# Attention softmax denominators: exponentiated score tiles summed by accumulating DMA before the ones-matmul, with the weight-tile buffering and value-product code reworked

A Trainium2 kernel in Tile, reviewed for correctness before it was run.

## The reference

~~~python
import numpy as np
import jax
import jax.numpy as jnp
def _softmax(x, axis=-1):
    return jax.nn.softmax(x, axis=axis)
def _gelu(x):
    return jax.nn.gelu(x, approximate=True)
def _silu(x):
    return jax.nn.silu(x)
def _sigmoid(x):
    return jax.nn.sigmoid(x)
def _layernorm(x, axis=-1, eps=1e-05):
    m = jnp.mean(x, axis=axis, keepdims=True)
    v = jnp.var(x, axis=axis, keepdims=True)
    return (x - m) / jnp.sqrt(v + eps)
def _scatter_add(tgt, idx, src, axis=0):
    return tgt.at[idx].add(src)
def _segment_sum(src, seg, n):
    return jax.ops.segment_sum(src, seg, n)
kernel_name = 'mk_sandwich_d1_jaxref_r4_4a7449'
def setup_inputs(seed: int=0):
    np.random.seed(seed)
    _w = jnp.asarray
    def _L0_attn_setup():
        import jax, jax.numpy as jnp
        import numpy as np
        import math
        HIDDEN = 512
        NUM_HEADS = 16
        HEAD_SIZE = HIDDEN // NUM_HEADS
        BATCH = 2
        SEQ = 512
        key = jax.random.key(seed)
        k_x, k_wq, k_bq, k_wo, k_bo = jax.random.split(key, 5)
        scale_in = 1.0 / math.sqrt(HIDDEN)
        return {'x': jax.random.normal(k_x, (BATCH, SEQ, HIDDEN), dtype=jnp.float32), 'Wqkv': jax.random.normal(k_wq, (HIDDEN, 3 * HIDDEN), dtype=jnp.float32) * scale_in, 'bqkv': jax.random.normal(k_bq, (3 * HIDDEN,), dtype=jnp.float32) * 0.01, 'Wo': jax.random.normal(k_wo, (HIDDEN, HIDDEN), dtype=jnp.float32) * scale_in, 'bo': jax.random.normal(k_bo, (HIDDEN,), dtype=jnp.float32) * 0.01}
    _L0_attn_in = _L0_attn_setup()
    def _L0_ffn_setup():
        import jax, jax.numpy as jnp
        import numpy as np
        ZERO_POINT = 128.0
        def _dequant(wq, scale):
            return (wq.astype(jnp.float32) - ZERO_POINT) * scale[:, None]
        key = jax.random.key(seed)
        ks = jax.random.split(key, 7)
        H, I = (512, 2048)
        B, S = (2, 512)
        hidden_state = jax.random.normal(ks[0], (B, S, H), dtype=jnp.float32)
        gate_w = jax.random.randint(ks[1], (I, H), 0, 64, dtype=jnp.int32)
        up_w = jax.random.randint(ks[2], (I, H), 0, 64, dtype=jnp.int32)
        down_w = jax.random.randint(ks[3], (H, I), 0, 64, dtype=jnp.int32)
        gate_scale = jax.random.uniform(ks[4], (I,), dtype=jnp.float32) * 0.02
        up_scale = jax.random.uniform(ks[5], (I,), dtype=jnp.float32) * 0.02
        down_scale = jax.random.uniform(ks[6], (H,), dtype=jnp.float32) * 0.02
        return {'hidden_state': hidden_state, 'gate_w': gate_w, 'gate_scale': gate_scale, 'up_w': up_w, 'up_scale': up_scale, 'down_w': down_w, 'down_scale': down_scale}
    _L0_ffn_in = _L0_ffn_setup()
    _d = {'L0_attn_x': _L0_attn_in['x'], 'L0_attn_Wqkv': _L0_attn_in['Wqkv'], 'L0_attn_bqkv': _L0_attn_in['bqkv'], 'L0_attn_Wo': _L0_attn_in['Wo'], 'L0_attn_bo': _L0_attn_in['bo'], 'L0_ffn_gate_w': _L0_ffn_in['gate_w'], 'L0_ffn_gate_scale': _L0_ffn_in['gate_scale'], 'L0_ffn_up_w': _L0_ffn_in['up_w'], 'L0_ffn_up_scale': _L0_ffn_in['up_scale'], 'L0_ffn_down_w': _L0_ffn_in['down_w'], 'L0_ffn_down_scale': _L0_ffn_in['down_scale']}
    _x0 = _d['L0_attn_x']
    _d['L0_attn_x'] = jax.random.normal(jax.random.fold_in(jax.random.key(seed), 1), (4, 1024, 512), dtype=_x0.dtype)
    del _x0
    return _d
def reference(L0_attn_x, L0_attn_Wqkv, L0_attn_bqkv, L0_attn_Wo, L0_attn_bo, L0_ffn_gate_w, L0_ffn_gate_scale, L0_ffn_up_w, L0_ffn_up_scale, L0_ffn_down_w, L0_ffn_down_scale):
    def _L0_attn_ref(x, Wqkv, bqkv, Wo, bo):
        import jax, jax.numpy as jnp
        import numpy as np
        import math
        HIDDEN = 512
        NUM_HEADS = 16
        HEAD_SIZE = HIDDEN // NUM_HEADS
        BATCH = 2
        SEQ = 512
        b, s, _ = x.shape
        kqv = x @ Wqkv + bqkv
        kqv = kqv.reshape(b, s, 3, NUM_HEADS, HEAD_SIZE)
        q = kqv[:, :, 0]
        k = kqv[:, :, 1]
        v = kqv[:, :, 2]
        scores = jnp.einsum('bsnh,btnh->bnst', k, q) / math.sqrt(HEAD_SIZE)
        ones = jnp.ones_like(scores)
        scores = jnp.triu(scores) + -10000.0 * jnp.tril(ones, k=-1)
        attn = jax.nn.softmax(scores, axis=2)
        out = jnp.einsum('bnkq,bknh->bqnh', attn, v)
        out = out.reshape(b, s, NUM_HEADS * HEAD_SIZE)
        return out @ Wo + bo
    def _L0_ffn_ref(hidden_state, gate_w, gate_scale, up_w, up_scale, down_w, down_scale):
        import jax, jax.numpy as jnp
        import numpy as np
        ZERO_POINT = 128.0
        def _dequant(wq, scale):
            return (wq.astype(jnp.float32) - ZERO_POINT) * scale[:, None]
        Wg = _dequant(gate_w, gate_scale)
        Wu = _dequant(up_w, up_scale)
        Wd = _dequant(down_w, down_scale)
        g = jnp.einsum('bsh,ih->bsi', hidden_state, Wg)
        u = jnp.einsum('bsh,ih->bsi', hidden_state, Wu)
        h = jax.nn.silu(g) * u
        return jnp.einsum('bsi,hi->bsh', h, Wd)
    x = L0_attn_x
    x = x + _layernorm(_L0_attn_ref(_layernorm(x, axis=-1), L0_attn_Wqkv, L0_attn_bqkv, L0_attn_Wo, L0_attn_bo), axis=-1)
    x = x + _layernorm(_L0_ffn_ref(_layernorm(x, axis=-1), L0_ffn_gate_w, L0_ffn_gate_scale, L0_ffn_up_w, L0_ffn_up_scale, L0_ffn_down_w, L0_ffn_down_scale), axis=-1)
    return x
_drawn_inputs = setup_inputs
def setup_inputs(seed=0):
    import zlib
    import numpy as np
    out = dict(_drawn_inputs(seed))
    spreads = {}
    factors = {}
    for name, (base, spread) in spreads.items():
        noise = np.random.default_rng([zlib.crc32(name.encode()), seed]).standard_normal(out[name].shape)
        drawn = base * np.exp(spread * noise) if base else spread * noise
        out[name] = jnp.asarray(drawn.astype(out[name].dtype))
    for name, factor in factors.items():
        out[name] = (out[name] * factor).astype(out[name].dtype)
    return out
~~~

## The kernel before

This version passed the check below.

~~~python
import math
from contextlib import ExitStack
import concourse.bass as bass
import concourse.tile as tile
from concourse import mybir
from concourse.bass import ts
from concourse.masks import make_identity
from concourse._compat import with_exitstack
F32 = mybir.dt.float32
F32R = mybir.dt.float32r
BF16 = mybir.dt.bfloat16
I32 = mybir.dt.int32
AF = mybir.ActivationFunctionType
ALU = mybir.AluOpType
AX = mybir.AxisListType
P = 128
MASKED = -10000.0
ZERO_POINT = 128.0
EPS = 1e-5
EXACT = 4096.0 - ZERO_POINT
@with_exitstack
def tile_attn_ffn_sandwich(
    ctx: ExitStack,
    tc: tile.TileContext,
    x: bass.AP,
    wqkv: bass.AP,
    bqkv: bass.AP,
    wo: bass.AP,
    bo: bass.AP,
    gate_wt: bass.AP,
    gate_s: bass.AP,
    up_wt: bass.AP,
    up_s: bass.AP,
    down_wt: bass.AP,
    down_s: bass.AP,
    out: bass.AP,
):
    nc = tc.nc
    B, S, H = x.shape
    I = gate_wt.shape[1]
    HC = H // P
    D = 32
    HPB = P // D
    NJ = S // P
    NT = B * NJ
    IC = I // P
    GT = 4
    RSQ = 1.0 / math.sqrt(D)
    IB = 256
    pre = {}
    keep = ctx.enter_context(tc.tile_pool(name="keep", bufs=1))
    dram = ctx.enter_context(
        tc.tile_pool(name="between", bufs=1, space=bass.MemoryType.DRAM)
    )
    x2 = dram.tile([B, S, H], F32, tag="x2", name="x2")
    ident = keep.tile([P, P], F32, tag="ident", name="ident")
    make_identity(nc, ident)
    minus_half = keep.tile([P, 1], F32, tag="minus_half", name="minus_half")
    nc.gpsimd.memset(minus_half, -0.5)
    def mean_rstd(pool, tiles, name):
        n = len(tiles)
        mv = pool.tile([P, n, 2], F32, tag="mv", name=f"mv_{name}")
        for i, t in enumerate(tiles):
            st = pool.tile([P, 6], F32, tag="st", name=f"st_{name}_{i}")
            nc.vector.bn_stats(st, t)
            nc.vector.bn_aggr(mv[:, i, :], st)
        rs = pool.tile([P, n], F32, tag="rs", name=f"rs_{name}")
        nc.gpsimd.tensor_scalar_add(rs, mv[:, :, 1], EPS)
        nc.gpsimd.tensor_tensor(
            mv[:, :, 1], rs, minus_half.to_broadcast((P, n)), ALU.pow
        )
        return mv
    def normalized(dst, src, mv, i):
        nc.vector.tensor_scalar(
            dst, src, mv[:, i, 0:1], mv[:, i, 1:2], ALU.subtract, ALU.mult
        )
    with ExitStack() as actx:
        pctx = actx.enter_context(ExitStack())
        wproj = pctx.enter_context(tc.tile_pool(name="a_proj", bufs=1))
        pxn = pctx.enter_context(tc.tile_pool(name="a_xn", bufs=2))
        def right(name, bufs):
            return actx.enter_context(tc.tile_pool(name=name, bufs=bufs, side="right"))
        e1, e2, e3, p4 = right("a_e1", 1), right("a_e2", 2), right("a_e3", 3), right("a_4", 4)
        cpool = right("a_w", 1)
        p1, p2, p3 = right("a_1", 1), right("a_2", 2), right("a_3", 3)
        ppt = right("a_pt", 5)
        ps_st = actx.enter_context(
            tc.tile_pool(name="a_st", bufs=1, space=bass.MemoryType.PSUM)
        )
        ps_big = actx.enter_context(
            tc.tile_pool(name="a_big", bufs=2, space=bass.MemoryType.PSUM)
        )
        ps_acc = actx.enter_context(
            tc.tile_pool(name="a_acc", bufs=1, space=bass.MemoryType.PSUM)
        )
        wsrc = wqkv.rearrange("(c p) n -> p c n", p=P)
        w_in = {}
        def load_w(hb, parts):
            for which in parts:
                t = wproj.tile([P, HC, P], F32, tag=f"w{which}{hb}", name=f"w{which}{hb}")
                o = which * H + hb * P
                nc.scalar.dma_start(t, wsrc[:, :, o : o + P])
                w_in[which, hb] = t
        wo_sb = cpool.tile([P, HC, H], F32, tag="wo", name="wo_sb")
        b_sb = cpool.tile([P, 3 * HC], F32, tag="b_in", name="b_sb")
        bo_sb = e1.tile([P, H], F32, tag="bo", name="bo_sb")
        nc.scalar.dma_start(b_sb, bqkv)
        load_w(0, range(2))
        rest = [lambda: load_w(0, [2])]
        for hb in range(1, HC):
            rest += [lambda hb=hb, k=k: load_w(hb, [k]) for k in range(3)]
        rest += [
            lambda: nc.scalar.dma_start(wo_sb, wo.rearrange("(c p) n -> p c n", p=P)),
            lambda: nc.scalar.dma_start(bo_sb, bo.to_broadcast((P, H))),
        ]
        bq_sb = cpool.tile([P, HC], F32, tag="bq", name="bq_sb")
        nc.vector.tensor_scalar_mul(bq_sb, b_sb[:, :HC], RSQ)
        ident_bf = cpool.tile([P, P], BF16, tag="ident_bf", name="ident_bf")
        nc.vector.tensor_copy(ident_bf, ident)
        bound = cpool.tile([P, P], F32, tag="bound", name="bound")
        nc.gpsimd.memset(bound, 3.0e38)
        nc.gpsimd.affine_select(
            out=bound, in_=bound, compare_op=ALU.is_ge, fill=MASKED, base=0,
            pattern=[[-1, P]], channel_multiplier=1,
        )
        zero = cpool.tile([P, 1], F32, tag="zero", name="zero")
        nc.gpsimd.memset(zero, 0.0)
        masked = cpool.tile([P, 1], F32, tag="masked", name="masked")
        nc.gpsimd.memset(masked, MASKED)
        ones = cpool.tile([P, D], F32, tag="ones", name="ones")
        nc.gpsimd.memset(ones, 1.0)
        ones_bf = cpool.tile([P, P], BF16, tag="ones_bf", name="ones_bf")
        nc.gpsimd.memset(ones_bf, 1.0)
        sel = cpool.tile([P, P], BF16, tag="sel", name="sel")
        nc.gpsimd.memset(sel, 0.0)
        for h in range(HPB):
            nc.gpsimd.memset(sel[h * D : h * D + 3, h * D : (h + 1) * D], 1.0)
        behind = e1.tile([P, S], F32, tag="behind", name="behind")
        nc.gpsimd.iota(
            behind, pattern=[[-1, S]], base=S - 1, channel_multiplier=0,
            allow_small_or_imprecise_dtypes=True,
        )
        least = [
            cpool.tile([P, 4, HPB], F32, tag=f"least{g}", name=f"least{g}")
            for g in range(S // 512)
        ]
        for g, t in enumerate(least):
            nc.gpsimd.memset(t, -MASKED)
        nc.gpsimd.affine_select(
            out=least[-1], in_=least[-1], compare_op=ALU.is_gt, fill=3.0e38,
            base=4 * P - 1, pattern=[[-P, 4], [0, HPB]], channel_multiplier=-1,
        )
        wide = [
            cpool.tile([P, 4, HPB, D], BF16, tag=f"wide{k}", name=f"wide{k}")
            for k in range(2)
        ]
        for t in wide:
            nc.gpsimd.memset(t, 0.0)
        blocks = [
            src[r * P : (r + 1) * P, k * 512 : (k + 1) * 512]
            for src in (gate_wt, up_wt, down_wt)
            for r in range(src.shape[0] // P)
            for k in range(src.shape[1] // 512)
        ]
        fits = keep.tile([1, 1], I32, tag="fits", name="fits")
        greatest = keep.tile([P, len(blocks)], F32, tag="greatest", name="greatest")
        actx.enter_context(
            tc.manual_schedule(
                engines={
                    mybir.EngineType.PE, mybir.EngineType.Activation,
                    mybir.EngineType.DVE, mybir.EngineType.Pool, mybir.EngineType.SP,
                }
            )
        )
        G = S // 512
        steps = [(b, hb, g) for b in range(B) for hb in range(HC) for g in range(G)]
        at = {}
        n_periods = 0
        for step in steps:
            at[step] = n_periods
            n_periods += 4 * (step[2] + 1)
        LEAD = 12
        state = {}
        later = []
        def by_columns(out, pairs):
            for c, (lhsT, rhs) in enumerate(pairs):
                for k in range(P // D):
                    nc.tensor.matmul(
                        out[k * D : (k + 1) * D, :],
                        lhsT=lhsT[:, k * D : (k + 1) * D],
                        rhs=rhs,
                        start=(c == 0),
                        stop=(c == len(pairs) - 1),
                    )
        def maxima(step, jj, k, halves, alone=False):
            b, hb, g = step
            if ("nm", step) not in state:
                state["nm", step] = e3.tile(
                    [P, 2, 4, HPB], F32, tag="nm", name=f"nm_{b}_{hb}_{g}"
                )
            nm = state["nm", step]
            qT, kT = state["q", b, hb], state["k", b, hb]
            j = 4 * g + jj
            n = min((j + 1) * P - 512 * k, 512)
            for u in halves:
                pool, tag = (ps_st, "st") if alone and u else (ps_big, "big")
                sc = pool.tile(
                    [P, 2, 512], F32, tag=tag,
                    name=f"sc_{b}_{hb}_{j}_{k}_{u}",
                )
                for h in (2 * u, 2 * u + 1):
                    nc.tensor.matmul(
                        sc[:, h % 2, :n],
                        lhsT=qT[h * D : (h + 1) * D, ts(j, P)],
                        rhs=kT[h * D : (h + 1) * D, 512 * k : 512 * k + n],
                        start=True,
                        stop=True,
                    )
                if k == g:
                    nc.vector.tensor_tensor(
                        sc[:, :, n - P : n], sc[:, :, n - P : n],
                        bound.unsqueeze(1).to_broadcast((P, 2, P)), ALU.min,
                    )
                nc.vector.tensor_reduce(
                    nm[:, k, jj, 2 * u : 2 * u + 2], sc[:, :, :n], AX.X, ALU.max, negate=True
                )
        def shift_parts(step):
            g = step[2]
            nm = state["nm", step]
            m = nm[:, 0]
            if g:
                nc.vector.tensor_tensor(m, m, nm[:, 1], ALU.min)
            nc.vector.tensor_tensor(m, m, least[g], ALU.min)
            w = wide[g % 2]
            nc.vector.tensor_copy(w[:, :, :, 0], m)
            nc.vector.tensor_tensor(m, m, w[:, :, :, 0], ALU.subtract)
            nc.vector.tensor_copy(w[:, :, :, 1], m)
            nc.vector.tensor_tensor(w[:, :, :, 2], m, w[:, :, :, 1], ALU.subtract)
        def shift_rows(step):
            b, hb, g = step
            w = wide[g % 2]
            pm = ps_big.tile([P, 4, P], BF16, tag="big", name=f"pm_{b}_{hb}_{g}")
            for jj in range(4):
                nc.tensor.transpose(
                    pm[:, jj, :], w[:, jj].rearrange("p h d -> p (h d)"), ident_bf
                )
            mT = p3.tile([P, 512], BF16, tag="mT", name=f"mT_{b}_{hb}_{g}")
            nc.scalar.copy(mT, pm.rearrange("p j n -> p (j n)"))
            state["mT", step] = mT
        def masked_part(step):
            b, hb, g = step
            mT, vl = state["mT", step], state["vl", b, hb]
            pb = ps_big.tile([P, 512], F32, tag="big", name=f"pb_{b}_{hb}_{g}")
            nc.tensor.matmul(pb, lhsT=sel, rhs=mT, start=True, stop=True)
            t1 = e2.tile([P, 512], F32, tag="t1", name=f"t1_{b}_{hb}_{g}")
            nc.scalar.activation(t1, pb, AF.Exp, bias=masked)
            t2 = e2.tile([P, 512], F32, tag="t2", name=f"t2_{b}_{hb}_{g}")
            def counts():
                if g == G - 1:
                    nc.gpsimd.memset(t1[:, 511:512], 0.0)
                nc.gpsimd.tensor_tensor(t2, behind[:, ts(g, 512)], t1, ALU.mult)
            def sums():
                nc.gpsimd.tensor_tensor(t1, t1, vl[:, 512 * g + 1 : 512 * g + 513], ALU.mult)
            later.extend((counts, sums))
            state["extra", step] = t1, t2
        def weights(step, c, halves):
            b, hb, g = step
            qT, kT, mT = state["q", b, hb], state["k", b, hb], state["mT", step]
            q0 = max(c * P, 512 * g)
            n = 512 * (g + 1) - q0
            st = {}
            for u in halves:
                pool, tag = (ps_big, "big") if u and len(halves) > 1 else (ps_st, "st")
                st[u] = pool.tile([P, 2, 512], F32, tag=tag, name=f"st_{b}_{hb}_{g}_{c}_{u}")
            heads = [h for u in halves for h in (2 * u, 2 * u + 1)]
            for h in heads:
                nc.tensor.matmul(
                    st[h // 2][:, h % 2, :n],
                    lhsT=ones_bf[h * D : h * D + 3, :],
                    rhs=mT[h * D : h * D + 3, 512 - n :],
                    start=True,
                    stop=False,
                )
            for h in heads:
                nc.tensor.matmul(
                    st[h // 2][:, h % 2, :n],
                    lhsT=kT[h * D : (h + 1) * D, ts(c, P)],
                    rhs=qT[h * D : (h + 1) * D, q0 : q0 + n],
                    start=False,
                    stop=True,
                )
            for u in halves:
                pT = ppt.tile([P, 2, 512], F32, tag="pT", name=f"pT_{b}_{hb}_{g}_{c}_{u}")
                nc.scalar.activation(pT[:, :, :n], st[u][:, :, :n], AF.Exp)
                if c >= 4 * g:
                    nc.gpsimd.affine_select(
                        out=pT[:, :, :P], in_=pT[:, :, :P], compare_op=ALU.is_ge, fill=0.0,
                        base=0, pattern=[[0, 2], [1, P]], channel_multiplier=-1,
                    )
                state["pT", step, c, u] = pT
        def values(step, c):
            b, hb, g = step
            v = state["vt", b, hb]
            n = 512 * (g + 1) - max(c * P, 512 * g)
            first, last = c == 0, c == 4 * g + 3
            if first:
                for t in ("po", "pd"):
                    state[t] = ps_acc.tile([P, 512], F32, tag=t, name=f"{t}_{b}_{hb}_{g}")
            pT = [state.pop(("pT", step, c, u)) for u in range(2)]
            for t in ("po", "pd"):
                for h in range(HPB):
                    nc.tensor.matmul(
                        state[t][h * D : (h + 1) * D, 512 - n :],
                        lhsT=v[:, c, h * D : (h + 1) * D] if t == "po" else ones,
                        rhs=pT[h // 2][:, h % 2, :n],
                        start=first,
                        stop=last,
                    )
        def finish(step):
            b, hb, g = step
            if g == 0:
                state["o", b, hb] = p2.tile(
                    [P, S], F32, tag=f"o{hb}", name=f"o_{b}_{hb}"
                )
            o = state["o", b, hb]
            t1, t2 = state.pop(("extra", step))
            nc.vector.tensor_tensor(t2, state["pd"], t2, ALU.add)
            nc.vector.tensor_tensor(t1, state["po"], t1, ALU.add)
            def divide(k):
                nc.vector.reciprocal(t2[:, ts(k, P)], t2[:, ts(k, P)])
                nc.gpsimd.tensor_tensor(
                    o[:, ts(4 * g + k, P)], t1[:, ts(k, P)], t2[:, ts(k, P)], ALU.mult
                )
            for k in range(4):
                later.append(lambda k=k: divide(k))
        def ln_load(b, j):
            xr = e3.tile([P, H], F32, tag="xr", name=f"xr_{b}_{j}")
            nc.sync.dma_start(xr, x[b, j * P : (j + 1) * P, :])
            state["xr", b, j] = xr
        def ln_stats(b, j):
            state["mv", b, j] = mean_rstd(p4, [state["xr", b, j]], f"a{b}_{j}")
        def ln_norm(b, j):
            xn = e2.tile([P, H], F32, tag="xn", name=f"xn_{b}_{j}")
            normalized(xn, state.pop(("xr", b, j)), state.pop(("mv", b, j)), 0)
            state["xn", b, j] = xn
        def ln_turn(b, j):
            if j == 0:
                state["xnT", b] = pxn.tile([P, HC, S], F32, tag="xnT", name=f"xnT_{b}")
            xn = state.pop(("xn", b, j))
            pt = ps_big.tile([P, HC, P], F32, tag="big", name=f"xt_{b}_{j}")
            for c in range(HC):
                nc.tensor.transpose(pt[:, c, :], xn[:, ts(c, P)], ident)
            nc.scalar.copy(state["xnT", b][:, :, ts(j, P)], pt)
        def project(b, hb, which, q):
            xnT = state["xnT", b]
            name = "qkv"[which], b, hb
            if name not in state:
                state[name] = (p3 if which < 2 else p1).tile(
                    [P, S], F32, tag=f"in{which}", name=f"in_{b}_{hb}_{which}"
                )
            pq = ps_big.tile([P, 256], F32, tag="big", name=f"pq_{b}_{hb}_{which}_{q}")
            by_columns(pq, [(w_in[which, hb][:, c, :], xnT[:, c, ts(q, 256)]) for c in range(HC)])
            t = state[name][:, ts(q, 256)]
            if which == 0:
                nc.scalar.activation(t, pq, AF.Identity, bias=bq_sb[:, hb : hb + 1], scale=RSQ)
            else:
                bias = b_sb[:, which * HC + hb : which * HC + hb + 1]
                nc.scalar.activation(t, pq, AF.Identity, bias=bias)
        def turn_v(b, hb, half):
            if half == 0:
                state["vt", b, hb] = p2.tile([P, NJ, P], F32, tag="vt", name=f"vt_{b}_{hb}")
            vT = state["v", b, hb]
            pv = ps_big.tile([P, 4, P], F32, tag="big", name=f"pv_{b}_{hb}_{half}")
            for i in range(4):
                nc.tensor.transpose(pv[:, i, :], vT[:, ts(4 * half + i, P)], ident)
            nc.vector.tensor_copy(state["vt", b, hb][:, 4 * half : 4 * half + 4, :], pv)
        def later_v(b, hb):
            vl = e2.tile([P, S + 1], F32, tag="vl", name=f"vl_{b}_{hb}")
            state["vl", b, hb] = vl
            nc.gpsimd.memset(vl[:, S : S + 1], 0.0)
            nc.vector.tensor_tensor_scan(
                vl[:, S - 1 :: -1], state.pop(("v", b, hb))[:, ::-1],
                zero.to_broadcast((P, S)), 0.0, ALU.add, ALU.add,
            )
        def project_out(b, j, half):
            if half == 0:
                xo = e2.tile([P, H], F32, tag="xo", name=f"xo_{b}_{j}")
                nc.sync.dma_start(xo, x[b, j * P : (j + 1) * P, :])
                state["y"] = e2.tile([P, H], F32, tag="y", name=f"y_{b}_{j}"), xo
            y, xo = state["y"]
            py = ps_big.tile([P, 256], F32, tag="big", name=f"py_{b}_{j}_{half}")
            by_columns(
                py, [(state["o", b, c][:, ts(j, P)], wo_sb[:, c, ts(half, 256)]) for c in range(HC)]
            )
            nc.vector.tensor_tensor(y[:, ts(half, 256)], py, bo_sb[:, ts(half, 256)], ALU.add)
            if half == 1:
                state["ymv", b, j] = mean_rstd(p4, [y], f"o{b}_{j}"), y, xo
        def store_out(b, j):
            mv, y, xo = state.pop(("ymv", b, j))
            normalized(y, y, mv, 0)
            nc.gpsimd.tensor_tensor(xo, xo, y, ALU.add)
            nc.sync.dma_start(x2[b, j * P : (j + 1) * P, :], xo)
        def look_load(n):
            if n < len(blocks):
                state["look", n] = e2.tile([P, 512], I32, tag="look", name=f"look_{n}")
                nc.sync.dma_start(state["look", n], blocks[n])
        def look(n):
            nc.vector.tensor_reduce(
                greatest[:, n : n + 1], state.pop(("look", n)), AX.X, ALU.max,
                apply_absolute_value=True,
            )
            look_load(n + 1)
        def ffn_begin():
            pctx.close()
            pool = ctx.enter_context(tc.tile_pool(name="pre", bufs=1))
            tiles = {
                "gs": [P, IC], "us": [P, IC], "ds": [P, H], "rows": [P, GT, H],
                "hi": [P, HC, GT * P], "lo": [P, HC, GT * P],
                "g": [P, HC, IB], "u": [P, HC, IB], "d": [P, IB // P, H],
            }
            for k, shape in tiles.items():
                dtype = F32 if k in ("gs", "us", "ds", "rows") else F32R
                pre[k] = pool.tile(shape, dtype, tag=f"pre_{k}", name=f"pre_{k}")
            raw = actx.enter_context(tc.tile_pool(name="a_raw", bufs=1))
            for i in range(GT):
                nc.sync.dma_start(pre["rows"][:, i, :], x2[0, i * P : (i + 1) * P, :])
            for k, src in (
                ("g", gate_wt.rearrange("(c p) i -> p c i", p=P)[:, :, :IB]),
                ("u", up_wt.rearrange("(c p) i -> p c i", p=P)[:, :, :IB]),
                ("d", down_wt.rearrange("(k p) h -> p k h", p=P)[:, : IB // P, :]),
            ):
                state["raw", k] = raw.tile(tiles[k], I32, tag=f"raw_{k}", name=f"raw_{k}")
                nc.sync.dma_start(state["raw", k], src)
            nc.sync.dma_start(pre["gs"], gate_s)
            nc.sync.dma_start(pre["us"], up_s)
            nc.sync.dma_start(pre["ds"], down_s.to_broadcast((P, H)))
        def ffn_stage(i):
            if i < GT:
                row = pre["rows"][:, i, :]
                xn = e2.tile([P, H], F32, tag="xn", name=f"xn2_{i}")
                normalized(xn, row, mean_rstd(p4, [row], f"f{i}"), 0)
                state["xn2", i] = xn
            if i > 0:
                xn = state.pop(("xn2", i - 1))
                pt = ps_big.tile([P, HC, P], F32, tag="big", name=f"xt2_{i - 1}")
                for c in range(HC):
                    nc.tensor.transpose(pt[:, c, :], xn[:, ts(c, P)], ident)
                hi, lo = (pre[k][:, :, ts(i - 1, P)] for k in ("hi", "lo"))
                nc.scalar.copy(hi, pt)
                nc.vector.tensor_tensor(lo, pt, hi, ALU.subtract)
            if i < 3:
                k = "gud"[i]
                nc.vector.tensor_scalar_add(pre[k], state.pop(("raw", k)), -ZERO_POINT)
        def check_weights():
            pf = ps_big.tile([P, P], F32, tag="big", name="pf")
            most = p4.tile([P, 1], F32, tag="most", name="most")
            nc.vector.tensor_reduce(most, greatest, AX.X, ALU.max)
            nc.tensor.transpose(pf[:1, :], most, ident)
            top = p4.tile([1, 1], F32, tag="top", name="top")
            nc.vector.tensor_reduce(top, pf[:1, :], AX.X, ALU.max)
            nc.vector.tensor_scalar(fits, top, EXACT, None, ALU.is_le)
        FULL = 1.75
        lanes = {k: [] for k in ("qk", "v", "out")}
        whole = {k: [] for k in ("rows", "ln", "turn")}
        emitted = {}
        def put(lane, cost, due, ready, f, *args):
            lane.append((cost, due, ready, f, args))
        def count(what):
            emitted[what] = emitted.get(what, 0) + 1
        def in_piece(b, hb, which, q):
            project(b, hb, which, q)
            count(("v" if which == 2 else "qk", b, hb))
        def ln_stage(b, j):
            if j < NJ:
                ln_load(b, j)
            if 0 <= j - 1 < NJ:
                ln_stats(b, j - 1)
            if 0 <= j - 2 < NJ:
                ln_norm(b, j - 2)
            if 0 <= j - 3 < NJ:
                ln_turn(b, j - 3)
            count(("ln", b))
        def turn_piece(b, hb, half):
            turn_v(b, hb, half)
            if half:
                later_v(b, hb)
        def out_piece(b, j, half):
            if half == 0 and ("ymv", b, j - 1) in state:
                store_out(b, j - 1)
            project_out(b, j, half)
        NQ = S // 256
        for b in range(B):
            here, after = at[b, 0, 0], at[b, 0, 0] + n_periods // B
            for j in range(NJ + 3):
                put(whole["ln"], 0, here - 24, lambda p, t=here - 46: p >= t, ln_stage, b, j)
            for hb in range(HC):
                i = at[b, hb, 0]
                for q in range(NQ):
                    for which in range(2):
                        put(lanes["qk"], FULL, i - LEAD - 1,
                            lambda p, b=b, i=i: p >= i - 24 and emitted.get(("ln", b)) == NJ + 3,
                            in_piece, b, hb, which, q)
                early = 2 if (b, hb) == (B - 1, HC - 1) else 0
                for q in range(NQ):
                    put(lanes["v"], FULL, i - 4 - 2 * early,
                        lambda p, b=b, i=i - early:
                            p >= i - 11 and emitted.get(("ln", b)) == NJ + 3,
                        in_piece, b, hb, 2, q)
                for half in range(2):
                    put(whole["turn"], 0, i - 2,
                        lambda p, b=b, hb=hb, n=NQ // 2 * (half + 1):
                            emitted.get(("v", b, hb), 0) >= n,
                        turn_piece, b, hb, half)
            for j in range(NJ):
                for half in range(2):
                    due = after + (36 if b == B - 2 else 15)
                    put(lanes["out"], FULL, min(due, n_periods - 1 if j < 4 else n_periods + 9),
                        lambda p, t=after - 5 if j < 4 else after + 3: p >= t,
                        out_piece, b, j, half)
            put(lanes["out"], 0.1, due, lambda p: True, store_out, b, NJ - 1)
        def heads(of, p):
            return sorted(
                (lane[0][1], k) for k, lane in of.items() if lane and lane[0][2](p)
            )
        def piece(lane):
            cost, due, ready, f, args = lane.pop(0)
            f(*args)
            return cost
        spare = [0.0]
        def rate(p):
            may = sorted(w[:2][::-1] for lane in lanes.values() for w in lane if w[2](p))
            got = total = 0.0
            for due, cost in may:
                total += cost
                got = max(got, total / max(due + 1 - p, 1))
            return got
        def fill(p, most):
            while most > 0:
                ahead = heads(lanes, p)
                if not ahead:
                    spare[0] = min(spare[0], FULL)
                    return
                due, k = ahead[0]
                if spare[0] < lanes[k][0][0] / 2 and due > p:
                    return
                spare[0] -= piece(lanes[k])
                most -= 1
        def fill_whole(p):
            ahead = heads(whole, p)
            if ahead:
                piece(whole[ahead[0][1]])
            return bool(ahead)
        while emitted.get(("ln", 0)) != NJ + 3:
            piece(whole["ln"])
            if emitted["ln", 0] >= NJ:
                rest.pop(0)()
            turned = emitted["ln", 0] - 3
            if turned > 0 and turned % 2 == 0:
                for _ in range(2):
                    piece(lanes["qk"])
        assert emitted["qk", 0, 0] == 2 * NQ
        units = []
        for step in steps:
            g = step[2]
            units += [(step, jj, 0) for jj in range(4) if g]
            units += [(step, jj, g) for jj in (3, 2, 1, 0)]
        tiles = [(step, c) for step in steps for c in range(4 * (step[2] + 1))]
        looks = iter(range(len(blocks)))
        look_load(0)
        for p in range(-LEAD, n_periods + 1):
            unit = units[p + LEAD] if p + LEAD < len(units) else None
            now = tiles[p] if 0 <= p < n_periods else None
            before = tiles[p - 1] if p >= 1 else None
            spare[0] = max(spare[0], -FULL / 2) + rate(p)
            if rest:
                rest.pop(0)()
            for u in range(2):
                if now and (unit or u == 0):
                    weights(*now, [u] if unit else range(2))
                if unit and now:
                    maxima(*unit, [1 - u])
                elif unit and u == 0:
                    maxima(*unit, range(2), alone=True)
                if later:
                    later.pop(0)()
                if u == 0:
                    if before:
                        values(*before)
                        if before[1] == 4 * before[0][2] + 3:
                            finish(before[0])
                    if not fill_whole(p) and (not now or now[1] - 4 * now[0][2] > 1):
                        fill(p, 1)
            if unit and unit[1:] == (0, unit[0][2]):
                shift_parts(unit[0])
                put(whole["rows"], 0, p, lambda q, p=p: q > p, shift_rows, unit[0])
            if now and now[1] == 1:
                put(whole["rows"], 0, p + 1, lambda q, p=p: q > p, masked_part, now[0])
            fill(p, 9)
            if p >= 0 and p % 4 != 3:
                n = next(looks, None)
                if n is not None:
                    look(n)
            if p > at[B - 1, HC - 1, 0] - LEAD and not pre and not (lanes["qk"] or lanes["v"]):
                ffn_begin()
                for i in range(GT + 1):
                    put(whole["ln"], 0, n_periods, lambda q, t=p + 3 + i: q >= t, ffn_stage, i)
                put(whole["ln"], 0, n_periods, lambda q: True, check_weights)
        for k in ("rows", "ln", "turn"):
            assert not whole[k], (k, len(whole[k]))
        while later:
            later.pop(0)()
        assert next(looks, None) is None and pre
        while lanes["out"]:
            piece(lanes["out"])
        assert not any(lanes.values()), lanes
    def ffn(exact):
        MM = F32R if exact else F32
        with ExitStack() as fctx:
            fctx.enter_context(
                tc.manual_schedule(
                    engines={
                        mybir.EngineType.PE, mybir.EngineType.Activation,
                        mybir.EngineType.DVE, mybir.EngineType.Pool,
                    }
                )
            )
            def pool(name, bufs, **kw):
                return fctx.enter_context(
                    tc.tile_pool(name=name, bufs=bufs, reuse_waits="tile", **kw)
                )
            wpool = pool("f_w", 1)
            p1 = pool("f_1", 1)
            p3 = pool("f_3", 3)
            p2 = pool("f_2", 2)
            p4 = pool("f_4", 4)
            spool = pool("f_stage", 3)
            e1 = pool("f_e", 1)
            ps_acc = pool("f_acc", 1, space=bass.MemoryType.PSUM)
            ps_gu = pool("f_gu", 4, space=bass.MemoryType.PSUM)
            gs_sb, us_sb, ds_sb = pre["gs"], pre["us"], pre["ds"]
            gw, uw, dw = [], [], []
            gsrc = gate_wt.rearrange("(c p) i -> p c i", p=P)
            usrc = up_wt.rearrange("(c p) i -> p c i", p=P)
            dsrc = down_wt.rearrange("(k p) h -> p k h", p=P)
            def load_blocks(k):
                for blocks, what, src, shape in (
                    (gw, "g", gsrc[:, :, ts(k, IB)], [P, HC, IB]),
                    (uw, "u", usrc[:, :, ts(k, IB)], [P, HC, IB]),
                    (dw, "d", dsrc[:, ts(k, IB // P), :], [P, IB // P, H]),
                ):
                    raw = spool.tile(shape, I32, tag="raw", name=f"raw_{what}{k}")
                    nc.sync.dma_start(raw, src)
                    w = wpool.tile(shape, MM, tag=f"{what}{k}", name=f"{what}{k}")
                    nc.vector.tensor_scalar_add(w, raw, -ZERO_POINT)
                    blocks.append(w)
            rows, means, xns, normed = {}, {}, {}, {}
            def load_rows(t0):
                b, j = divmod(t0, NJ)
                t = p2.tile([P, GT, H], F32, tag="x2", name=f"x2_{t0}")
                rows[t0] = [t[:, i, :] for i in range(GT)]
                for i, row in enumerate(rows[t0]):
                    nc.sync.dma_start(row, x2[b, (j + i) * P : (j + i + 1) * P, :])
            def layernorm_means(t0, tiles):
                mv = mean_rstd(p4, [rows[t0][i] for i in tiles], f"f{t0 + tiles[0]}")
                for k, i in enumerate(tiles):
                    means[t0 + i] = mv, k
            def layernorm_tile(t0, i):
                if i == 0:
                    if exact and t0 // GT % 2 == 0:
                        normed[t0] = [pre["hi"], pre["lo"]]
                    else:
                        normed[t0] = [
                            (p1 if exact else p2).tile(
                                [P, HC, GT * P], MM, tag=f"xnT2{k}", name=f"xnT2{k}_{t0}"
                            )
                            for k in range(1 + exact)
                        ]
                xn = p2.tile([P, H], F32, tag="xn2", name=f"xn2_{t0 + i}")
                normalized(xn, rows[t0][i], *means[t0 + i])
                xns[t0 + i] = xn
            def layernorm_turn(t0, i):
                xn = xns.pop(t0 + i)
                pt = ps_gu.tile([P, HC, P], F32, tag="gu", name=f"xt2_{t0 + i}")
                for c in range(HC):
                    nc.tensor.transpose(pt[:, c, :], xn[:, ts(c, P)], ident)
                parts = [t[:, :, ts(i, P)] for t in normed[t0]]
                nc.scalar.copy(parts[0], pt)
                if exact:
                    nc.vector.tensor_tensor(parts[1], pt, parts[0], ALU.subtract)
            def gate_up(t0, i):
                pg = ps_gu.tile([P, 512], F32, tag="gu", name=f"pg_{t0}_{i}")
                pu = ps_gu.tile([P, 512], F32, tag="gu", name=f"pu_{t0}_{i}")
                xnT = normed[t0]
                for dst, w in ((pg, gw), (pu, uw)):
                    for c in range(HC):
                        for k, part in enumerate(xnT):
                            nc.tensor.matmul(
                                dst,
                                lhsT=w[i * P // IB][:, c, ts(i % (IB // P), P)],
                                rhs=part[:, c, :],
                                start=(c == 0 and k == 0),
                                stop=(c == HC - 1 and k == len(xnT) - 1),
                            )
                s = p2.tile([P, 512], F32, tag="s", name=f"s_{t0}_{i}")
                nc.scalar.activation(s, pg, AF.Silu, scale=gs_sb[:, i : i + 1])
                h = (p2 if exact else p3).tile([P, 512], F32, tag="h", name=f"h_{t0}_{i}")
                nc.vector.scalar_tensor_tensor(
                    h, pu, us_sb[:, i : i + 1], s, ALU.mult, ALU.mult
                )
                if not exact:
                    return [h]
                parts = [
                    p3.tile([P, 512], F32R, tag=f"h{k}", name=f"h{k}_{t0}_{i}")
                    for k in range(2)
                ]
                nc.scalar.copy(parts[0], h)
                nc.vector.tensor_tensor(parts[1], h, parts[0], ALU.subtract)
                return parts
            acc = {}
            def down(t0, i, h, tiles=range(GT)):
                if i == 0:
                    acc[t0] = [
                        ps_acc.tile([P, H], F32, tag=f"acc{t}", name=f"acc_{t0}_{t}")
                        for t in range(GT)
                    ]
                for t in tiles:
                    for k, part in enumerate(h):
                        nc.tensor.matmul(
                            acc[t0][t],
                            lhsT=part[:, ts(t, P)],
                            rhs=dw[i * P // IB][:, i % (IB // P), :],
                            start=(i == 0 and k == 0),
                            stop=(i == IC - 1 and k == len(h) - 1),
                        )
            def empty(t0, i):
                if i == 0:
                    out_y[t0] = e1.tile([P, GT, H], F32, tag="y2", name=f"y2_{t0}"), {}
                nc.vector.tensor_tensor(out_y[t0][0][:, i, :], acc[t0][i], ds_sb, ALU.mult)
            def measure(t0, i):
                y, mv = out_y[t0]
                mv[i] = mean_rstd(p4, [y[:, i, :]], f"y{t0 + i}")
            def store(t0, i, last=False):
                y, mv = out_y[t0]
                b, j = divmod(t0 + i, NJ)
                normalized(y[:, i, :], y[:, i, :], mv[i], 0)
                add = nc.vector if last else nc.gpsimd
                add.tensor_tensor(y[:, i, :], y[:, i, :], rows[t0][i], ALU.add)
                nc.sync.dma_start(out[b, j * P : (j + 1) * P, :], y[:, i, :])
            out_y = {}
            if exact:
                for blocks, k in (gw, "g"), (uw, "u"), (dw, "d"):
                    blocks.append(pre[k])
                rows[0] = [pre["rows"][:, i, :] for i in range(GT)]
                normed[0] = [pre["hi"], pre["lo"]]
            else:
                load_rows(0)
                layernorm_means(0, range(GT))
                for i in range(GT):
                    layernorm_tile(0, i)
                    layernorm_turn(0, i)
                load_blocks(0)
            kept = []
            for t0 in range(0, NT, GT):
                for i in range(IC):
                    kept.append((t0, i, gate_up(t0, i)))
                    if t0 == 0 and i % 2 == 0 and i < IC - 2:
                        load_blocks(i // 2 + 1)
                    was, nxt = t0 - GT, t0 + GT
                    if was >= 0 and 1 <= i <= 2:
                        for t in (2 * i - 2, 2 * i - 1):
                            measure(was, t)
                    if was >= 0 and 2 <= i <= 5:
                        store(was, i - 2)
                    if nxt < NT and i == 5:
                        load_rows(nxt)
                    if nxt < NT and i == 7:
                        layernorm_means(nxt, range(GT))
                    if nxt < NT and 0 <= i - 9 < GT:
                        layernorm_turn(nxt, i - 9)
                    if nxt < NT and 0 <= i - 8 < GT:
                        layernorm_tile(nxt, i - 8)
                    if len(kept) > 1 and (nxt < NT or i < IC - 2):
                        done = kept.pop(0)
                        down(*done)
                        if done[1] == IC - 1:
                            for t in range(GT):
                                empty(done[0], t)
            t0 = NT - GT
            for t in range(GT + 1):
                if t < GT:
                    for step in kept[:-1]:
                        down(*step, [t])
                if t > 0:
                    down(*kept[-1], [t - 1])
                    if t > 1:
                        empty(t0, t - 2)
                        measure(t0, t - 2)
                    if t > 2:
                        store(t0, t - 3)
            empty(t0, GT - 1)
            measure(t0, GT - 1)
            store(t0, GT - 2)
            store(t0, GT - 1, last=True)
    all_fit = nc.values_load(fits, min_val=0, max_val=1)
    with tc.If(all_fit == 1) as branch:
        ffn(True)
    with branch.Else():
        ffn(False)
def kernel(**inputs):
    import numpy as np
    import concourse.bacc as bacc
    from concourse.bass_utils import run_bass_kernel_spmd
    a = {k: np.asarray(v) for k, v in inputs.items()}
    x = a["L0_attn_x"]
    columns = lambda v: np.ascontiguousarray(v.reshape(-1, P).T)
    row = lambda v: np.ascontiguousarray(v.reshape(1, -1))
    given = {
        "x": x,
        "wqkv": a["L0_attn_Wqkv"],
        "bqkv": columns(a["L0_attn_bqkv"]),
        "wo": a["L0_attn_Wo"],
        "bo": row(a["L0_attn_bo"]),
        "gate_wt": np.ascontiguousarray(a["L0_ffn_gate_w"].T),
        "gate_s": columns(a["L0_ffn_gate_scale"]),
        "up_wt": np.ascontiguousarray(a["L0_ffn_up_w"].T),
        "up_s": columns(a["L0_ffn_up_scale"]),
        "down_wt": np.ascontiguousarray(a["L0_ffn_down_w"].T),
        "down_s": row(a["L0_ffn_down_scale"]),
    }
    nc = bacc.Bacc("TRN2", target_bir_lowering=False, num_devices=1)
    arrays, args = {}, []
    for name, v in given.items():
        v = np.ascontiguousarray(v)
        arrays[f"in_{name}"] = v
        args.append(
            nc.dram_tensor(f"in_{name}", v.shape, mybir.dt.from_np(v.dtype), kind="ExternalInput").ap()
        )
    args.append(nc.dram_tensor("out_0", x.shape, F32, kind="ExternalOutput").ap())
    with tile.TileContext(nc) as tc:
        tile_attn_ffn_sandwich(tc, *args)
    r = run_bass_kernel_spmd(nc, [arrays], core_ids=[0])
    return r.results[0]["out_0"]
~~~

## The change

For query groups with g > 0, the change takes most of the denominator work off the tensor engine. The exponentiated tile of key block 0 becomes a running sum. GpSimd-issued DMAs with `accum_op=ALU.add` add key blocks 1 to 4 to it, and one ones-matmul over that sum plus the three narrower diagonal blocks gives `pd`. The weight-tile pool grows from 5 to 8 buffers because the last three blocks now wait until the final key block.

~~~diff
--- before.py
+++ after.py
@@ -82,9 +82,9 @@
             return actx.enter_context(tc.tile_pool(name=name, bufs=bufs, side="right"))
         e1, e2, e3, p4 = right("a_e1", 1), right("a_e2", 2), right("a_e3", 3), right("a_4", 4)
         cpool = right("a_w", 1)
         p1, p2, p3 = right("a_1", 1), right("a_2", 2), right("a_3", 3)
-        ppt = right("a_pt", 5)
+        ppt = right("a_pt", 8)
         ps_st = actx.enter_context(
             tc.tile_pool(name="a_st", bufs=1, space=bass.MemoryType.PSUM)
         )
         ps_big = actx.enter_context(
@@ -289,9 +289,15 @@
                     start=False,
                     stop=True,
                 )
             for u in halves:
-                pT = ppt.tile([P, 2, 512], F32, tag="pT", name=f"pT_{b}_{hb}_{g}_{c}_{u}")
+                to_sum = g > 0 and c == 0
+                pT = (p2 if to_sum else ppt).tile(
+                    [P, 2, 512], F32, tag="sum" if to_sum else "pT",
+                    name=f"pT_{b}_{hb}_{g}_{c}_{u}",
+                )
+                if to_sum:
+                    state["sum", step, u] = pT
                 nc.scalar.activation(pT[:, :, :n], st[u][:, :, :n], AF.Exp)
                 if c >= 4 * g:
                     nc.gpsimd.affine_select(
                         out=pT[:, :, :P], in_=pT[:, :, :P], compare_op=ALU.is_ge, fill=0.0,
@@ -305,18 +311,34 @@
             first, last = c == 0, c == 4 * g + 3
             if first:
                 for t in ("po", "pd"):
                     state[t] = ps_acc.tile([P, 512], F32, tag=t, name=f"{t}_{b}_{hb}_{g}")
-            pT = [state.pop(("pT", step, c, u)) for u in range(2)]
-            for t in ("po", "pd"):
+            def product(t, pT, n, start, stop):
                 for h in range(HPB):
                     nc.tensor.matmul(
                         state[t][h * D : (h + 1) * D, 512 - n :],
                         lhsT=v[:, c, h * D : (h + 1) * D] if t == "po" else ones,
                         rhs=pT[h // 2][:, h % 2, :n],
-                        start=first,
-                        stop=last,
+                        start=start,
+                        stop=stop,
                     )
+            pT = [state["pT", step, c, u] for u in range(2)]
+            product("po", pT, n, first, last)
+            if g == 0:
+                product("pd", pT, n, first, last)
+            elif c > 4 * g:
+                waiting = state.setdefault(("pd", step), [])
+                waiting.append((pT, n))
+                if last:
+                    total = [state.pop(("sum", step, u)) for u in range(2)]
+                    waiting.insert(0, (total, 512))
+                    for k, (t, n) in enumerate(waiting):
+                        product("pd", t, n, k == 0, k == len(waiting) - 1)
+        def add_up(step, c, u):
+            if 0 < c <= 4 * step[2]:
+                nc.gpsimd.dma_start(
+                    state["sum", step, u], state["pT", step, c, u], accum_op=ALU.add
+                )
         def finish(step):
             b, hb, g = step
             if g == 0:
                 state["o", b, hb] = p2.tile(
@@ -582,8 +604,10 @@
                 elif unit and u == 0:
                     maxima(*unit, range(2), alone=True)
                 if later:
                     later.pop(0)()
+                if before:
+                    add_up(*before, u)
                 if u == 0:
                     if before:
                         values(*before)
                         if before[1] == 4 * before[0][2] + 3:
~~~

## The check

The check is the build for the chip, then a run in the instruction-level simulator with its race detector on. The run must end, and the outputs must be finite and agree with the reference within bounds. The ways it can end:

A. it passes
B. a data race: two accesses to the same memory (SBUF, PSUM or DRAM) that nothing orders, a PSUM bank conflict among them
C. a semaphore race: a wait that different increments can meet, or an increment or clear that is not ordered with a wait and can change what the wait sees
D. deadlock or hang: instructions wait on each other for ever, whether the build finds the cycle, the simulator stops, or the run times out
E. NaN or inf turns up in an output or on the way
F. wrong values: finite, but they differ from the reference by more than the check allows
G. a read of memory that was never written or still holds another tile's data, or an access out of bounds
H. the build refuses the kernel: no space, an operand or instruction that the hardware rules do not allow, or a check of the builder such as low-precision accumulation
I. the chip stops the program with an error

## The review, before the run

**SBUF space (highest risk).** Every `right(...)` pool stays open for the whole attention phase, beside `keep`, `a_proj` and `a_xn` on the left. Here S = 1024, H = 512, HC = 4. Bytes per partition, each tag costing bufs × size with small tiles padded to 32 B:

- `keep`: about 768.
- `a_proj`: 12 × 2048 = 24576.
- `a_xn`: 2 × 16384 = 32768.
- `a_e1` (`bo`, `behind`): 6144.
- `a_e2` (`t1 t2 xn xo y look` at 2048, `vl` at 4128): 16416 × 2 = 32832.
- `a_e3` (`nm`, `xr`): 2176 × 3 = 6528.
- `a_4`: about 640.
- `a_w`: about 11936, of which `wo` is 8192.
- `a_1` (`in2`): 4096.
- `a_3` (`in0`, `in1`, `mT`): 9216 × 3 = 27648.
- `a_2` before (`o0..o3`, `vt`): 20480 × 2 = 40960.
- `a_pt` before: 5 × 4096 = 20480.

The old total is about 209376 B, or 204.5 KiB. The Trainium skill's "SBUF — State Buffer" page gives 224 KiB active and about 208 KiB (212992 B) usable after the DMA-descriptor scratch. The old kernel therefore has about 3.6 KB spare, less than one more 4096 B `pT` buffer.

The change adds 3 × 4096 through `right("a_pt", 8)`. It also adds a `"sum"` tag of `[P, 2, 512]` F32 in two-buffer `p2`, another 8192. The new total is about 229856 B, or 224.5 KiB. That is roughly 16.5 KiB over the usable space and slightly over the active size too.

Nothing offsets this. `pctx.close()` frees the left pools only for `pre` and `a_raw` (51328 of their 57344 B), and the peak comes before it, with all right-hand pools open. No tag was removed or narrowed.

**`pT` slot count, if it fitted.** Blocks 5, 6 and 7 stay alive until `values` at c == 7. By then the next step's block 0 has allocated one or two tiles, so 6 + 2 = 8 slots. The next step's c0 tiles take the slots of c4, whose `add_up` and `po` reads come three periods earlier. There is no circular wait.

**`sum` slots.** Two halves fill two slots. The `pd` read is at period at+8 and the next g = 1 step begins at at+12. Safe.

**Ordering on `sum`.** ACT writes it and PE reads it for `po` at c == 0, in period at+1. The first `add_up`, for c == 1, comes in period at+2. Later accumulates write the same tile, and the final matmul reads it. All are tracked tile accesses in program order, so Tile supplies the waits between successive accumulating DMAs. The c == 4 mask from `affine_select` is emitted before its accumulate.

**Half-1 call after `values`.** `add_up(*before, 1)` runs after `values(*before)`. The `pT` entry is now indexed, not popped. The `sum` entry is popped only at c == 7, where `0 < c <= 4` is false. No missing key.

**Shapes and PSUM.** For c ≤ 4, n = 512, so the accumulates cover equal full tiles. Blocks 5 to 7 have n = 384, 256 and 128. The 512-wide `total` goes first with `start`, so every column is written before narrower accumulation. `finish` reads `pd` after `values` has emitted the last product.

**Names.** `("pd", step)` does not collide with `"pd"`. Rebinding `t` and `n` in the last loop is harmless, since `product` takes its own.

**DMA rule.** Accumulate is issued from GpSimd with F32 on both sides, which is legal.

**Numerics.** The sum is fp32 in another order; the difference is negligible.

**Least trust:** `ppt = right("a_pt", 8)` together with the `"sum"` tag in two-buffer `p2`. The remaining doubt is whether the allocator packs tighter than bufs × size per tag.

Chances: A 0.09, B 0.03, C 0.01, D 0.03, E 0.01, F 0.02, G 0.01, H 0.79, I 0.01.
Forecast: H

## The result

The version was refused by the build.

~~~text
ValueError: Not enough space for pool "a_pt" with 32 kb per partition, max_allocated=0 in MemoryType.SB. There was 15.375 kb per partition left
  Pool allocated at kernel.py:82
  line 864, in kernel: tile_attn_ffn_sandwich(tc, *args)
~~~

## The repair

A later version passed the same check. Against the failing version:

~~~diff
--- before.py
+++ after.py
@@ -83,7 +83,7 @@
         e1, e2, e3, p4 = right("a_e1", 1), right("a_e2", 2), right("a_e3", 3), right("a_4", 4)
         cpool = right("a_w", 1)
         p1, p2, p3 = right("a_1", 1), right("a_2", 2), right("a_3", 3)
-        ppt = right("a_pt", 8)
+        ppt = right("a_pt", 6)
         ps_st = actx.enter_context(
             tc.tile_pool(name="a_st", bufs=1, space=bass.MemoryType.PSUM)
         )
@@ -244,7 +244,7 @@
                 nc.tensor.transpose(
                     pm[:, jj, :], w[:, jj].rearrange("p h d -> p (h d)"), ident_bf
                 )
-            mT = p3.tile([P, 512], BF16, tag="mT", name=f"mT_{b}_{hb}_{g}")
+            mT = p2.tile([P, 512], BF16, tag="mT", name=f"mT_{b}_{hb}_{g}")
             nc.scalar.copy(mT, pm.rearrange("p j n -> p (j n)"))
             state["mT", step] = mT
         def masked_part(step):
@@ -252,9 +252,9 @@
             mT, vl = state["mT", step], state["vl", b, hb]
             pb = ps_big.tile([P, 512], F32, tag="big", name=f"pb_{b}_{hb}_{g}")
             nc.tensor.matmul(pb, lhsT=sel, rhs=mT, start=True, stop=True)
-            t1 = e2.tile([P, 512], F32, tag="t1", name=f"t1_{b}_{hb}_{g}")
+            t1 = e1.tile([P, 512], F32, tag="t1", name=f"t1_{b}_{hb}_{g}")
             nc.scalar.activation(t1, pb, AF.Exp, bias=masked)
-            t2 = e2.tile([P, 512], F32, tag="t2", name=f"t2_{b}_{hb}_{g}")
+            t2 = e1.tile([P, 512], F32, tag="t2", name=f"t2_{b}_{hb}_{g}")
             def counts():
                 if g == G - 1:
                     nc.gpsimd.memset(t1[:, 511:512], 0.0)
@@ -341,7 +341,7 @@
         def finish(step):
             b, hb, g = step
             if g == 0:
-                state["o", b, hb] = p2.tile(
+                state["o", b, hb] = (p2 if hb < HC - 1 else p1).tile(
                     [P, S], F32, tag=f"o{hb}", name=f"o_{b}_{hb}"
                 )
             o = state["o", b, hb]
~~~

## Which parts matter

Each of these was run through the same check:

- only the part of the repair at lines 86 to 86 (from `ppt = right("a_pt", 8)`) of the failing version: was refused by the build, as before
- only the part of the repair at lines 247 to 247 (from `mT = p3.tile([P, 512], BF16, tag="mT", name=f"mT_{b}_{hb}_{g}")`) of the failing version: was refused by the build, as before
- only the part of the repair at lines 255 to 257 (from `t1 = e2.tile([P, 512], F32, tag="t1", name=f"t1_{b}_{hb}_{g}")`) of the failing version: was refused by the build, as before
- only the part of the repair at lines 344 to 344 (from `state["o", b, hb] = p2.tile(`) of the failing version: was refused by the build, as before
- the repair without its part at lines 86 to 86 (from `ppt = right("a_pt", 8)`) of the failing version: was refused by the build, as before
- the repair without its part at lines 247 to 247 (from `mT = p3.tile([P, 512], BF16, tag="mT", name=f"mT_{b}_{hb}_{g}")`) of the failing version: was refused by the build, as before

## Why

The fault is a shortage of SBUF space. Two changed places ask for it: `ppt = right("a_pt", 8)` and the new tile with `tag="sum" if to_sum else "pT"`, taken from `p2` when `to_sum` holds.

A `[P, 2, 512]` F32 tile is 4096 B per partition. Raising `a_pt` from 5 to 8 buffers adds 12 KiB. The `sum` tag in two-buffer `p2` adds 2 × 4 KiB = 8 KiB. The change asks for 20 KiB more and gives nothing back.

The message agrees. `a_pt` is the last of the right-hand SBUF pools to be opened. By then `keep`, `a_proj`, `a_xn` and the other right-hand pools are reserved, `p2` with its new tag included. The tool reports 15.375 KiB left and 32 KiB wanted, so the request is 16.625 KiB short.

The old version's spare follows from the same figures. Without the `sum` tag, 15.375 + 8 = 23.375 KiB would have been left for a 20 KiB `a_pt`, which leaves 3.375 KiB. Adding 20 KiB to 3.375 KiB spare gives the same 16.625 KiB shortfall. By this arithmetic either addition alone overflows too, as would even one extra `pT` buffer at 4 KiB (not run). Line 82 in the message is the helper `right`; the pool name identifies the caller.

The repair gives space back in four places:

- `right("a_pt", 6)`: 2 × 4 KiB = 8 KiB.
- `mT` from `p3` to `p2`: one 1 KiB BF16 buffer.
- `t1` and `t2` from `e2` to `e1`: one 2 KiB buffer each, 4 KiB.
- `o3` to `p1` through `(p2 if hb < HC - 1 else p1)`: one `[P, S]` F32 buffer, 4 KiB.

The sum is 17 KiB against a need of 16.625 KiB, so 0.375 KiB is left over.

The runs of parts fit these numbers. Each part alone gives at most 8 KiB, and each was refused. The repair without its `a_pt` part gives 9 KiB and was refused. Without the `mT` part it gives 16 KiB, 0.625 KiB too little, and was refused. The repair without the `t1`/`t2` part or without the `o3` part would give 13 KiB each, 3.625 KiB short; neither was run. By the arithmetic all four parts are needed.

This is a cure: fewer bytes are requested, and no limit or check is loosened. The price is less buffering for those tiles, and the full check passed with it.

The algorithm itself is untouched by the repair. `product`, `add_up`, the accumulating `dma_start`, the `waiting` list and the `sum` tag are the same in the passing version, so they have no fault that this check finds.

The message does not print the allocator's limit. Whether a different set of reductions would do as well is not settled.

## On a chip

The build stops, so nothing reaches a chip. The limit is physical as well: if the allocator's budget is the roughly 208 KiB that the Trainium skill's "SBUF — State Buffer" page calls usable, the request comes to about 224.6 KiB, above even the 224 KiB of active memory per partition. That the budget is 208 KiB rests on the page, since the message does not state it.

## The review in hindsight

The forecast was right in letter and cause. The deciding step was to total every open pool in bytes per partition and set the 12 KiB and 8 KiB additions against the old spare. The review got "roughly 16.5 KiB over" where the tool's figures give 16.625 KiB. Its old spare, about 3.6 KB, is 3456 B by the tool's figures. Nothing printed shows where the small gap of about 160 B lies.

One step stopped short: "so 6 + 2 = 8 slots". It counted the tiles live in the order of emission and did not ask how few slots would do. The next step's block 0 may wait for a slot instead. In the loop, `weights(*now, ...)` for u == 0 comes before `values(*before)`, and the ACT write can stall until the `pd` matmuls in `values` release the `pT` tiles of block 5. Those matmuls do not need the stalled write, and where `unit` is set they come before the u == 1 `weights` call on the tensor engine. The passing version with `right("a_pt", 6)` shows that six suffice, so eight was a preference that cost 8 KiB.

## What to carry to other kernels

When a change raises a pool's `bufs` or adds a tag to a multi-buffer pool, total bufs × bytes over all pools open at that moment and compare the addition with the spare, not with the whole memory. A kernel that passes may have only a few KiB left, here 3.375 KiB per partition. When trimming, add up what each reduction frees: here a 1 KiB buffer decided whether the build passed. Also separate the slots that are needed to make progress from those that only allow overlap.
